# A change to a kernel

A Trainium2 kernel in raw Bass. Each change is traced through the code before it is run; then its result is given, and at the end why.

## The inputs

From the reference program:

~~~python
kernel_name = 'mk_hybrid_d1_jaxref_r8_3c020f'
~~~

The reference program's inputs, by name, type and shape:

~~~text
L0_attn_a_hidden_states: float32 [4, 512, 128]
L0_attn_a_rms1_w: float32 [128]
L0_attn_a_rms2_w: float32 [128]
L0_attn_a_in_proj_w: float32 [128, 512]
L0_attn_a_conv_w: float32 [256, 1, 4]
L0_attn_a_conv_b: float32 [256]
L0_attn_a_x_proj_w: float32 [256, 96]
L0_attn_a_dt_proj_w: float32 [64, 256]
L0_attn_a_dt_proj_b: float32 [256]
L0_attn_a_A_log: float32 [256, 16]
L0_attn_a_D_skip: float32 [256]
L0_attn_a_out_proj_w: float32 [256, 128]
L0_attn_a_router_w: float32 [128, 8]
L0_attn_a_Wg: float32 [8, 128, 512]
L0_attn_a_Wu: float32 [8, 128, 512]
L0_attn_a_Wd: float32 [8, 512, 128]
L0_attn_b_W_dq: float32 [64, 128]
L0_attn_b_W_uq: float32 [128, 64]
L0_attn_b_W_dkv: float32 [64, 128]
L0_attn_b_W_uk: float32 [128, 64]
L0_attn_b_W_uv: float32 [128, 64]
L0_attn_b_W_o: float32 [128, 128]
L0_ffn_w_gate: int32 [384, 128]
L0_ffn_w_up: int32 [384, 128]
L0_ffn_w_down: int32 [128, 384]
~~~

## The kernel

This version passes the check below. Parts that the changes do not touch are left out, as marked.

~~~python
from contextlib import ExitStack
import concourse.bass as bass
from concourse import mybir
F32 = mybir.dt.float32
BF16 = mybir.dt.bfloat16
I32 = mybir.dt.int32
U32 = mybir.dt.uint32
ALU = mybir.AluOpType
ACT = mybir.ActivationFunctionType
AX = mybir.AxisListType.X
P = 128
EPS = 1e-5
NEG = -1.0e38
class Chain:
    def __init__(self, eng, sem):
        self.eng, self.sem, self.n = eng, sem, 0
    def link(self, ins):
        self.n += 1
        ins.then_inc(self.sem, 1)
        self.eng.wait_ge(self.sem, self.n)
def build(nc, x_in, rms1_w, rms2_w, in_proj_w, conv_w, conv_b, x_proj_w, dt_proj_w, dt_proj_b,
          A_log, D_skip, out_proj_w, router_w, Wg, Wu, Wd, W_dq, W_uq, W_dkv, W_uk, W_uv, W_o,
          w_gate, w_up, w_down, out):
    NB, L, D = x_in.shape
    NT = NB * L // P
    TB = L // P
    DI = in_proj_w.shape[1] // 2
    CT = DI // P
    NS = A_log.shape[1]
# ... lines 30 to 36 left out
    NH, HS = 16, D // 16
    HG = 4
    HB = 2
    HL = HB * L
    QS = float(HS) ** -0.5
# ... lines 42 to 46 left out
    with ctx:
        def sb(name, shape, dt=F32):
            return ctx.enter_context(nc.sbuf_tensor(name, shape, dt))
        def sem(name):
            return ctx.enter_context(nc.semaphore(name))
        ps = ctx.enter_context(nc.psum_tensor("ps", [P, 8, 512], F32))
        def bank(k, n=1):
            return ps[:, k, :] if n == 1 else ps[:, k:k + n, :]
# ... lines 55 to 57 left out
        xT = sb("xT", [P, 2, L])
        stats = sb("stats", [P, NT, 6])
        mv = sb("mv", [P, NT, 2])
        small = sb("small", [P, 4, NT])
        ident = sb("ident", [P, P])
        cmask = sb("cmask", [P, L])
        identb = sb("identb", [P, P], BF16)
        kmask = sb("kmask", [P, P], BF16)
        neghalf = sb("neghalf", [P, NT])
        moew = sb("moew", [P, 2, 3, FF])
# ... lines 68 to 78 stand in the diff
        wtok = sb("wtok", [P, NT, NE])
        iota8 = sb("iota8", [P, NE])
        wqq = sb("wqq", [P, D])
        junk_r = sb("junk_r", [P, 2 * TB])
# ... lines 83 to 89 stand in the diff
            n = 1
            for s in shape:
                n *= s
            words = n if dt != BF16 else n // 2
            a = arena[:, at[0]:at[0] + words]
            at[0] += words
            assert at[0] <= ARENA, at[0]
            if dt != F32:
                a = a.bitcast(dt)
            names = " ".join(f"a{i}" for i in range(len(shape)))
            if len(shape) == 1:
                return a
            return a.rearrange(f"p ({names}) -> p {names}", **{f"a{i}": s for i, s in enumerate(shape)})
# ... lines 103 to 114 left out
        sel = carve([2 * NS, P], BF16)
# ... lines 116 to 124 left out
        bc3 = carve([HL], BF16)
# ... lines 126 to 131 left out
        at[0] = scan_from
        bs = carve([2, HL])
# ... lines 134 to 140 stand in the diff
        wflt = carve([3, HID])
        adq, auq, adkv, auk, auv, ao = (carve([P]) for _ in range(6))
# ... lines 143 to 145 left out
        hh = carve([2, FT, L])
        at[0] = 0
# ... lines 148 to 160 stand in the diff
        s_x = [sem(f"x_loaded{b}") for b in range(NB)]
        s_w = sem("mamba_weights_loaded")
# ... lines 163 to 171 left out
        s_wpc = sem("weight_prep_copied")
# ... lines 173 to 183 left out
        s_dts = sem("dt_ready")
        s_bc3 = sem("bc_split_ready")
# ... lines 186 to 191 stand in the diff
        s_dl = sem("delta_ready")
        s_dx = sem("dx_ready")
        s_bps = sem("b_broadcast_done")
        s_cps = sem("c_broadcast_done")
        s_bs = sem("b_copied")
# ... lines 197 to 199 left out
        s_hc = sem("hC_ready")
        s_ys = sem("y_summed")
# ... lines 202 to 226 left out
        s_fd = sem("ffn_down_done")
        s_fa = sem("ffn_added")
# ... lines 229 to 244 stand in the diff
        s_ot = sem("o_copied")
        s_ott = sem("o_transposed")
        s_ya = sem("attn_added")
        block = ctx.enter_context(nc.Block())
        def wait(eng, s, n):
            if not isinstance(n, int) or n > 0:
# ... lines 251 to 256 stand in the diff
                 (w2c[:, :], rms2_w.rearrange("(p o) -> p o", o=1)),
                 (ipw[:, :], in_proj_w), (dtw[0:RK, :], dt_proj_w), (rw[:, :], router_w),
# ... lines 259 to 261 left out
        for e in range(CT):
            rows = x_proj_w[e * P:e * P + P, :]
# ... lines 264 to 267 left out
        def turn(rows, cols=P):
# ... lines 269 to 272 left out
        for src, dst in ((0, wgT), (1, wuT), (2, None)):
# ... lines 274 to 278 left out
        prep += [(turn(QL), auq[:, 0:QL], ident[:], True, auqT[0:QL, :], 0),
                 (turn(P), ao[:, :], ident[:], True, aoT[:, :], 0),
                 (turn(P), adq[0:QL, :], auqT[0:QL, :], False, wqq[:], n0 + 1),
                 (turn(P), auqT[0:QL, :], adq[0:QL, :], False, aqqT[:, :], n0 + 1),
                 (turn(KVL), auk[:, 0:KVL], aqqT[:, :], False, akT[0:KVL, :], n0 + 4),
                 (turn(KVL), auv[:, 0:KVL], aoT[:, :], False, av[0:KVL, :], n0 + 2),
# ... lines 285 to 295 stand in the diff
            sp.sem_inc(s_acc, 2)
            for b in range(NB):
                sp.dma_start(x[:, tiles(b), :], xd[b]).then_inc(s_x[b], 16)
            for dst, src in (
# ... lines 300 to 304 left out
            ):
                sp.dma_start(dst, src).then_inc(s_aw, 16)
            with sp.Fori(0, NE // 2) as pair:
                e0 = pair * 2
                for k in range(2):
                    sp.wait_ge(s_dn, e0 * 4 + 4 * (k + 1))
                    e = e0 + k
                    for i, w in enumerate((Wg, Wu)):
                        sp.dma_start(moew[:, k, i, :],
# ... lines 314 to 319 stand in the diff
            sp.wait_ge(s_out, 16 * NB)
        @block.gpsimd
        def _(pool):
            G = nc.gpsimd
            ch = Chain(pool, s_pch)
            G.memset(ident[:], 0.0)
# ... lines 326 to 333 stand in the diff
            G.affine_select(out=cmask[:, L - P:L], in_=cmask[:, L - P:L], compare_op=ALU.is_ge, fill=NEG,
                            base=0, pattern=[[-1, P]], channel_multiplier=1)
            G.affine_select(out=kmask[:], in_=kmask[:], compare_op=ALU.is_ge, fill=NEG,
                            base=0, pattern=[[1, P]], channel_multiplier=-1)
            G.iota(iota8[:], pattern=[[1, NE]], base=0, channel_multiplier=0,
                   allow_small_or_imprecise_dtypes=True)
# ... lines 340 to 357 stand in the diff
                G.tensor_tensor(small[:, 2, col:col + width], small[:, src, col:col + width],
                                neghalf[:, col:col + width], ALU.pow).then_inc(s_rstd, 1)
            for h in range(HB):
                for c in range(HB):
                    b = HB * h + c
                    powers(5 * h + 2 * c + 1, TB * b, TB)
                    powers(5 * h + 2 * c + 2, TB * b, TB)
                for c in range(HB):
                    pool.wait_ge(s_dl, HB * h + c + 1)
                    G.tensor_tensor(dx[:, :, c * L:c * L + L], delta[:, :, c * L:c * L + L],
                                    xc[:, :, c * L:c * L + L], ALU.mult).then_inc(s_dx, 1)
                pool.wait_ge(s_dx, HB * h + HB)
                with pool.Fori(0, NS // 2) as pair:
                    n0 = pair * 2
                    for k in range(2):
                        n = n0 + (h * NS + k)
                        pool.wait_ge(s_bs, n + 1)
                        for e in range(CT):
                            pool.wait_ge(s_scan, 2 * n + e + 1)
# ... lines 377 to 385 stand in the diff
            ch = Chain(act, s_ach)
            for dst, src in loads:
                act.dma_start(dst, src).then_inc(s_w, 16)
            S.preload_act_table(ACT.Exp)
            act.wait_ge(s_w, 16 * len(loads))
            S.activation(aneg[:, :, :], aneg[:, :, :], ACT.Exp).then_inc(s_aexp, 1)
            act.wait_ge(s_aw, 16 * 9)
            S.copy(wflt[:, :, :], wint[:, :, :]).then_inc(s_wflt, 1)
            for h in range(HB):
                for c in range(HB):
                    b = HB * h + c
                    act.wait_ge(s_tr, b + 1)
                    S.activation(xT[:, c, :], bank(c), ACT.Copy, scale=w1c[:, 0:1]).then_inc(s_xT, 1)
                for c in range(HB):
                    b = HB * h + c
                    banks = ((2, 3, 4, 5), (6, 7, 0, 1))[c]
                    for e in range(CT):
                        act.wait_ge(s_ip, 4 * b + e + 1)
                        S.copy(xip[:, c, e, 4:4 + L], bank(banks[e])).then_inc(s_xi, 1)
                    for e in range(CT):
                        act.wait_ge(s_ip, 4 * b + 2 + e + 1)
                        S.activation(zs[:, e, c * L:c * L + L], bank(banks[2 + e]), ACT.Silu).then_inc(s_zs, 1)
                for c in range(HB):
                    b = HB * h + c
                    for e in range(CT):
                        act.wait_ge(s_cv, 2 * b + e + 1)
                        S.activation(xc[:, e, c * L:c * L + L], bank((2, 6)[c] + e), ACT.Silu,
                                     bias=convb[:, e:e + 1]).then_inc(s_xc, 1)
# ... lines 414 to 437 left out
                for c in range(HB):
                    b = HB * h + c
                    act.wait_ge(s_tr2, b + 1)
                    S.activation(h2T[:, b, :], bank(6 + c), ACT.Copy, scale=w2c[:, 0:1]).then_inc(s_h2T, 1)
                act.wait_ge(s_rx, h + 1)
                S.activation(small_r(h), small_r(h), ACT.Exp).then_inc(s_re, 1)
            act.wait_ge(s_wt, HB)
            S.preload_act_table(ACT.Silu)
            with act.Fori(0, NE // 2) as pair:
                e0 = pair * 2
                for j in range(2 * NB):
                    for f in range(FT):
# ... lines 450 to 452 left out
                        S.activation(sg[:, f % 2, :], bank(f % 2), ACT.Silu).then_inc(s_sg, 1)
            def ffn(p):
                for b in range(NB):
                    q = p * NB + b
                    act.wait_ge(s_ft, q + 1)
                    S.copy(xT[:, b % 2, :], bank(6 + b % 2)).then_inc(s_fxT, 1)
                    for f in range(HT):
                        m = q * HT + f
                        act.wait_ge(s_fg, m + 1)
                        wait(act, s_fh, m - 1)
                        S.activation(fsg[:, m % 2, :], bank(m % 2), ACT.Silu, scale=DQ).then_inc(s_fs, 1)
            ffn(0)
# ... lines 465 to 504 stand in the diff
            V = nc.vector
            ch = Chain(dve, s_dch)
            count = {"var": 0}
            def moments(src, b, n=TB):
# ... lines 509 to 515 left out
            def power(n):
                count["var"] += 1
                n.then_inc(s_var, 1)
                dve.wait_ge(s_rstd, count["var"])
# ... lines 520 to 527 left out
            V.tensor_copy(identb[:], ident[:])
            V.tensor_copy(sel[:, :, :], selr[:, :].unsqueeze(2).to_broadcast([P, 2 * NS, P]))
            for e in range(CT):
                for k in range(DC):
                    V.tensor_scalar(convd[:, e, k, :], ident[:], convw[:, e, k:k + 1], None, ALU.mult)
                last = V.tensor_scalar(dskd[:, e, :], ident[:], dsk[:, e:e + 1], None, ALU.mult)
# ... lines 534 to 549 stand in the diff
                    sl = slice(TB * b, TB * b + TB)
                    dve.wait_ge(s_x[b], 16)
                    moments(x, b)
                    power(V.tensor_scalar(small[:, 1, sl], mv[:, sl, 1], EPS, None, ALU.add))
# ... lines 554 to 566 left out
                for c in range(HB):
                    b = HB * h + c
                    cs = slice(c * L, c * L + L)
                    src = ps[0:96, (5, 1)[c], :]
# ... lines 571 to 577 left out
                for c in range(HB):
# ... lines 579 to 583 left out
                    V.scalar_tensor_tensor(u[:, c, :, :], v[:, c, :, :], -1.0, v[:, c, :, :],
                                           ALU.mult, ALU.min).then_inc(s_v, 1)
                for c in range(HB):
                    b = HB * h + c
                    dve.wait_ge(s_u, b + 1)
                    V.scalar_tensor_tensor(delta[:, :, c * L:c * L + L], v[:, c, :, :], 0.0, u[:, c, :, :],
                                           ALU.max, ALU.add).then_inc(s_dl, 1)
# ... lines 591 to 594 left out
                with dve.Fori(0, NS // 2) as pair:
                    n0 = pair * 2
                    for k in range(2):
                        n = n0 + (h * NS + k)
                        for e in range(CT):
                            dve.wait_ge(s_da, 2 * n + e + 1)
                            dve.wait_ge(s_dbx, 2 * n + e + 5)
                            dve.wait_ge(s_hc, 2 * n + e + 1)
                            V.tensor_tensor_scan(hst[:, e, :], dA[:, k, e, :], dBx[:, k, e, :], 0.0,
                                                 ALU.mult, ALU.add).then_inc(s_scan, 1)
                        dve.wait_ge(s_cps, n + 1)
# ... lines 606 to 616 stand in the diff
                    b = HB * h + c
                    dve.wait_ge(s_op, b + 1)
                    V.tensor_tensor(r[:, tiles(b), :], bank(4 + c).rearrange("p (j d) -> p j d", j=TB),
                                    r[:, tiles(b), :], ALU.add).then_inc(s_r, 1)
                dve.wait_ge(s_r, HB * h + HB)
                sl = slice(2 * TB * h, 2 * TB * h + 2 * TB)
# ... lines 623 to 637 left out
                V.tensor_tensor(sc, lg, m8.unsqueeze(2).to_broadcast([P, NTH, NE]), ALU.subtract).then_inc(s_rx, 1)
# ... lines 639 to 655 left out
            with dve.Fori(0, NE // 2) as pair:
# ... lines 657 to 664 left out
                def add(j):
# ... lines 666 to 680 left out
            def layernorm(b, k, done):
                sl = slice(TB * b, TB * b + TB)
# ... lines 683 to 688 left out
            def ffn(p):
                def head(b):
                    if p == 0:
                        ch.link(V.tensor_tensor(x[:, tiles(b), :], x[:, tiles(b), :], r[:, tiles(b), :], ALU.add))
                    else:
                        dve.wait_ge(s_ya, TB * (b + 1))
                    wait(dve, s_ft, p * NB + b - 1)
                    layernorm(b, b % 2, s_fn)
                def hid(b, f):
# ... lines 698 to 700 left out
                    if f == 0:
                        wait(dve, s_fd, p * NB + b - 1)
                    V.tensor_tensor(fhh[:, b % 2, f, :], fsg[:, m % 2, :], bank(2 + m % 2), ALU.mult).then_inc(s_fh, 1)
                def add(b):
                    q = p * NB + b
                    dve.wait_ge(s_fd, q + 1)
                    V.scalar_tensor_tensor(x[:, tiles(b), :], bank(4 + b % 2).rearrange("p (j d) -> p j d", j=TB),
                                           DQ * DQ, x[:, tiles(b), :], ALU.mult, ALU.add).then_inc(s_fa, 1)
                head(0)
                for b in range(NB):
                    if b + 1 < NB:
                        head(b + 1)
                    for f in range(HT):
                        hid(b, f)
                        if f == 1 and b:
                            add(b - 1)
# ... lines 717 to 766 stand in the diff
            T = nc.tensor
            def mm(o, l, rr, start=True, stop=True):
                return T.matmul(o, l, rr, start=start, stop=stop)
            pe.wait_ge(s_const, 2)
            pe.wait_ge(s_wflt, 1)
            pe.wait_ge(s_aw, 16 * 9)
# ... lines 773 to 779 stand in the diff
                    pe.wait_ge(s_rx, h)
                for c in range(HB):
                    b = HB * h + c
                    pe.wait_ge(s_nb, b + 1)
                    for j in range(TB):
                        last = T.transpose(ps[:, c, j * P:j * P + P], nb[:, c, j, :], ident[:])
                    last.then_inc(s_tr, 1)
                pe.wait_ge(s_xT, HB * h + HB)
                for c in range(HB):
                    banks = ((2, 3, 4, 5), (6, 7, 0, 1))[c]
                    for m in range(4):
                        mm(bank(banks[m]), ipw[:, m * P:m * P + P], xT[:, c, :]).then_inc(s_ip, 1)
# ... lines 792 to 812 left out
                for c in range(HB):
                    b = HB * h + c
                    pe.wait_ge(s_dts, b + 1)
                    for e in range(CT):
                        mm(bank((2, 6)[c] + e), dtw[0:RK, e * P:e * P + P], dts[0:RK, c, :]).then_inc(s_dtp, 1)
                pe.wait_ge(s_v, HB * h + HB)
                pe.wait_ge(s_bc3, HB * h + HB)
# ... lines 820 to 853 stand in the diff
                        for e in range(CT):
                            last = mm(ps[:, 4 + c, j * P:j * P + P], zs[:, e, c * L + j * P:c * L + j * P + P],
# ... lines 856 to 897 left out
            def ffn(p):
# ... lines 899 to 905 left out
                def gate_up(b, f):
                    m = (p * NB + b) * HT + f
                    wait(pe, s_fh, m - 1)
                    mm(bank(m % 2), wgT[:, f * P:f * P + P], xT[:, b % 2, :]).then_inc(s_fg, 1)
                    mm(bank(2 + m % 2), wuT[:, f * P:f * P + P], xT[:, b % 2, :]).then_inc(s_fu, 1)
                def down(b):
                    q = p * NB + b
                    pe.wait_ge(s_fh, q * HT + HT)
                    wait(pe, s_fa, q - 1)
# ... lines 915 to 927 left out
                            down(b - 1)
# ... lines 929 to 1017 stand in the diff
_INS = ["L0_attn_a_" + n for n in _INS] + ["L0_attn_b_" + n for n in
# ... lines 1019 to 1021 left out
def kernel(**inputs):
# ... lines 1023 to 1027 left out
    arrays, args = {}, []
    for name in _INS:
        a = _np.ascontiguousarray(inputs[name])
        arrays[f"in_{name}"] = a
        args.append(nc.dram_tensor(f"in_{name}", a.shape, _mybir.dt.from_np(a.dtype), kind="ExternalInput").ap())
# ... lines 1033 to 1036 left out
~~~

## The check

Each version is built for the chip and then run in the instruction-level simulator with its race detector on. The run must end, and the outputs must be finite and agree with the reference within bounds. A version can fail by a data race, a semaphore race, a deadlock, NaN or inf, wrong values, a read of memory that it has not written, or a refusal by the build. The simulator fills memory that was never written with NaN and refuses most reads of bytes that still belong to an earlier tile.

## Change 1, to the kernel above

~~~diff
--- before.py
+++ after.py
@@ -68,11 +68,8 @@
         wgT = sb("wgT", [P, HID])
         wuT = sb("wuT", [P, HID])
         wdT = sb("wdT", [P, HT, D])
-        wqm = sb("wqm", [P, HG, D])
         mT = sb("mT", [P, D])
         vx = sb("vx", [P, D])
-        hmask = sb("hmask", [P, HG])
-        hone = sb("hone", [P, HG])
         w1c = sb("w1c", [P, 1])
         w2c = sb("w2c", [P, 1])
         rw = sb("rw", [P, NE])
@@ -83,7 +80,7 @@
         rmax = sb("rmax", [P, 2 * TB, 8])
         ridx = sb("ridx", [P, 2 * TB, 8], U32)
         req = sb("req", [P, 2, 2 * TB, NE])
-        ARENA = 35 * 1024
+        ARENA = 38 * 1024
         arena = sb("arena", [P, ARENA])
         at = [0]
         def carve(shape, dt=F32):
@@ -134,7 +131,7 @@
         dA = carve([2, CT, HL])
         dBx = carve([2, CT, HL])
         hst = carve([CT, HL])
-        hC = carve([CT, HL])
+        hC = carve([2, CT, HL])
         assert v_to <= at[0]
         at[0] = scan_from
         wint = carve([3, HID], I32)
@@ -148,13 +145,20 @@
         fsg = carve([2, L])
         fhh = carve([2, HT, L])
         at[0] = 0
-        qm = carve([HG, L])
-        qa = carve([2, HG, L])
-        km = carve([2, HG, L])
-        vv = carve([2, TB, NH, 32])
-        pt = carve([2, HG, L])
-        ot = carve([HG, L])
-        zm = carve([TB, HG, P])
+        QR = 7 * HS
+        MR = QR + 3
+        qq = carve([NB, NH // 2, L], BF16)
+        kk = carve([NB, NH // 2, L], BF16)
+        vv = carve([NB, TB, NH, 32])
+        pt = carve([2, 4, L])
+        ot = carve([4, L])
+        qp = carve([2, 3, L], BF16)
+        qr = carve([2, L])
+        nm = carve([2, TB, 2, NH // 2])
+        nr = carve([2, TB, 2, NH // 2])
+        m3 = carve([2, TB, 2, 3, NH // 2], BF16)
+        mrow = carve([2, L], BF16)
+        onesr = carve([NH // 2, L], BF16)
         junk = carve([2, L])
         rs = carve([TB, NH])
         yn = carve([TB, D])
@@ -186,6 +190,8 @@
         s_dtp = sem("dt_proj_done")
         s_v = sem("softplus_input_ready")
         s_aexp = sem("exp_A_ready")
+        s_ones = sem("ones_placed")
+        s_vv1 = sem("values_cleared")
         s_vv0 = sem("attn_buffers_cleared")
         s_rs = sem("reciprocal_sum_ready")
         s_u = sem("softplus_log_ready")
@@ -229,16 +235,19 @@
         s_an = sem("attn_normalised")
         s_at = sem("attn_transposed")
         s_axT = sem("attn_xT_ready")
-        s_aq = sem("attn_q_done")
-        s_ak = sem("attn_k_done")
+        s_aq = sem("attn_qk_done")
         s_av = sem("attn_v_done")
-        s_qm = sem("q_masked")
-        s_km = sem("k_masked")
+        s_qh = sem("first_part_ready")
+        s_qr = sem("rest_ready")
+        s_qp = sem("parts_ready")
+        s_qk = [sem(f"qk_rows_placed{b}") for b in range(NB)]
         s_vv = sem("v_ready")
         s_s1 = sem("scores_q_major")
         s_mx = sem("row_max_ready")
-        s_zq = sem("q_with_max_done")
-        s_qa = sem("q_with_max_ready")
+        s_m3 = sem("max_parts_ready")
+        s_mt = sem("max_transposed")
+        s_mr = sem("max_rows_ready")
+        s_mp = [sem(f"max_rows_placed{b}") for b in range(NB)]
         s_s2 = sem("scores_k_major")
         s_ex = sem("exp_done")
         s_pv = sem("pv_done")
@@ -251,6 +260,7 @@
                 eng.wait_ge(s, n)
         def tiles(b):
             return slice(TB * b, TB * b + TB)
+        max_rows = bank(7).bitcast(BF16)[0:3 * NH, 0:L]
         def small_r(h):
             return wtok[:, 2 * TB * h:2 * TB * h + 2 * TB, :]
         loads = [(w1c[:, :], rms1_w.rearrange("(p o) -> p o", o=1)),
@@ -285,11 +295,30 @@
                  (turn(P), adkv[0:KVL, :], akT[0:KVL, :], False, mT[:], n0 + 5),
                  (turn(P), adkv[0:KVL, :], av[0:KVL, :], False, vx[:], n0 + 6)]
         NPREP = len(prep)
+        PAIRS, UNITS, LAG = NH // 2, (NH // 4) * TB, 2
+        steps = [("project", 0), ("project", 1)]
+        for a in range(NB * PAIRS + PAIRS + LAG):
+            b, j = divmod(a, PAIRS)
+            if b < NB:
+                steps.append(("maxima", b, j))
+                if j == PAIRS - 1:
+                    steps.append(("place_max", b))
+                if j == 3 and b + 2 < NB:
+                    steps.append(("project", b + 2))
+            for c in (2 * (a - PAIRS - LAG), 2 * (a - PAIRS - LAG) + 1):
+                if 0 <= c < NB * UNITS:
+                    steps.append(("unit", c))
+                    if c % UNITS == UNITS - 1:
+                        steps.append(("finish", c // UNITS))
+        def attend(**parts):
+            for name, *args in steps:
+                if name in parts:
+                    parts[name](*args)
         @block.sync
         def _(sp):
             sp.sem_inc(s_dbx, 4)
             sp.sem_inc(s_scan, 4)
-            sp.sem_inc(s_ys, 2)
+            sp.sem_inc(s_ys, 4)
             sp.sem_inc(s_hc, 2)
             sp.sem_inc(s_hm, 2)
             sp.sem_inc(s_dn, 8)
@@ -314,6 +343,23 @@
                                      w[bass.ds(e, 1), :, :].rearrange("e p f -> (e p) f")).then_inc(s_mw[k], 16)
                     sp.dma_start(moew[:, k, 2, :].rearrange("p (t d) -> p t d", t=FT),
                                  Wd[bass.ds(e, 1), :, :].rearrange("e (t p) d -> p (e t) d", p=P)).then_inc(s_mw[k], 16)
+            sp.wait_ge(s_vv0, 2)
+            for b in range(NB):
+                for r in range(2):
+                    sp.dma_start(kk[64 * r + QR:64 * r + MR, b, :, :], onesr[0:3, :, :]).then_inc(s_ones, 16)
+            def project(b):
+                for w, (dst, parts) in enumerate(((qq, (0, 0, 1, 0, 2, 1, 1)), (kk, (0, 1, 0, 2, 0, 1, 2)))):
+                    sp.wait_ge(s_qp, 2 * (2 * b + w) + 2)
+                    for n, part in enumerate(parts):
+                        for r in range(2):
+                            sp.dma_start(dst[64 * r + HS * n:64 * r + HS * n + HS, b, :, :],
+                                         qp[64 * r:64 * r + 64, w, part, :]).then_inc(s_qk[b], 16)
+            def place_max(b):
+                sp.wait_ge(s_mr, b + 1)
+                for r in range(2):
+                    sp.dma_start(qq[64 * r + QR:64 * r + MR, b, :, :],
+                                 mrow[3 * PAIRS * r:3 * PAIRS * (r + 1), b % 2, :]).then_inc(s_mp[b], 16)
+            attend(project=project, place_max=place_max)
             for b in range(NB):
                 sp.wait_ge(s_fa, NB + b + 1)
                 sp.dma_start(od[b], x[:, tiles(b), :]).then_inc(s_out, 16)
@@ -326,8 +372,6 @@
             G.memset(selr[:, :], 0.0)
             G.memset(cmask[:], 0.0)
             G.memset(kmask[:], 0.0)
-            G.memset(hmask[:], 0.0)
-            G.memset(hone[:], 0.0)
             ch.link(G.memset(neghalf[:], -0.5))
             G.affine_select(out=ident[:], in_=ident[:], compare_op=ALU.not_equal, fill=1.0, base=0,
                             pattern=[[-1, P]], channel_multiplier=1).then_inc(s_const, 1)
@@ -340,18 +384,6 @@
             for q in range(3):
                 ch.link(G.affine_select(out=selr[:, :], in_=selr[:, :], compare_op=ALU.not_equal, fill=1.0,
                                         base=-2 * NS * q, pattern=[[-1, 2 * NS]], channel_multiplier=1))
-            for g in range(4):
-                sl = slice(32 * g, 32 * g + 32)
-                ch.link(G.memset(hmask[sl, :], 1.0))
-                ch.link(G.affine_select(out=hmask[sl, :], in_=hmask[sl, :], compare_op=ALU.is_ge, fill=0.0,
-                                        base=0, pattern=[[-HS, HG]], channel_multiplier=1))
-                ch.link(G.affine_select(out=hmask[sl, :], in_=hmask[sl, :], compare_op=ALU.is_ge, fill=0.0,
-                                        base=HS - 1, pattern=[[HS, HG]], channel_multiplier=-1))
-                ch.link(G.affine_select(out=hone[sl, 0:HG - 1], in_=hone[sl, 0:HG - 1], compare_op=ALU.not_equal,
-                                        fill=1.0, base=-HS, pattern=[[-HS, HG - 1]], channel_multiplier=1))
-                ch.link(G.affine_select(out=hone[sl, HG - 1:HG], in_=hone[sl, HG - 1:HG],
-                                        compare_op=ALU.not_equal, fill=1.0, base=0,
-                                        pattern=[[-HS, 1]], channel_multiplier=1))
             pool.sem_inc(s_const, 1)
             def powers(n, col, width, src=1):
                 pool.wait_ge(s_var, n)
@@ -377,9 +409,32 @@
                             G.tensor_tensor(dBx[:, k, e, :], dx[:, e, :], bs[:, k, :],
                                             ALU.mult).then_inc(s_dbx, 1)
                 powers(5 * h + 5, 2 * TB * h, 2 * TB)
-            for p in range(3):
+            def ffn_powers(p):
                 for b in range(NB):
                     powers(5 * HB + NB * p + b + 1, TB * b, TB)
+            ffn_powers(0)
+            def project(b):
+                powers(5 * HB + NB + b + 1, TB * b, TB)
+                for w in range(2):
+                    n = 2 * b + w
+                    pool.wait_ge(s_qr, n + 1)
+                    if b:
+                        pool.wait_ge(s_qk[b - 1], 16 * 14 * (w + 1))
+                    G.tensor_copy(qp[:, w, 1, :], qr[:, w, :]).then_inc(s_qp, 1)
+                    pool.wait_ge(s_qp, 2 * n + 1)
+                    G.tensor_tensor(qp[:, w, 2, :], qr[:, w, :], qp[:, w, 1, :], ALU.subtract).then_inc(s_qp, 1)
+            def place_max(b):
+                k = b % 2
+                pool.wait_ge(s_mx, (b + 1) * NH * TB)
+                wait(pool, s_mt, b - 1)
+                src, rest = nm[:, k, :, :, :], nr[:, k, :, :, :]
+                first, second, third = (m3[:, k, :, :, c, :] for c in range(3))
+                ch.link(G.tensor_copy(first, src))
+                ch.link(G.tensor_tensor(rest, src, first, ALU.subtract))
+                ch.link(G.tensor_copy(second, rest))
+                G.tensor_tensor(third, rest, second, ALU.subtract).then_inc(s_m3, 1)
+            attend(project=project, place_max=place_max)
+            ffn_powers(2)
         @block.scalar
         def _(act):
             S = nc.scalar
@@ -465,40 +520,33 @@
             def project(b):
                 act.wait_ge(s_at, b + 1)
                 S.copy(xT[:, b % 2, :], bank(7)).then_inc(s_axT, 1)
-                act.wait_ge(s_aq, b + 1)
-                for i in range(HG):
-                    S.activation(qm[:, i, :], bank(7), ACT.Copy, scale=hmask[:, i:i + 1]).then_inc(s_qm, 1)
-                act.wait_ge(s_ak, b + 1)
-                for i in range(HG):
-                    S.activation(km[:, b % 2, i, :], bank(7), ACT.Identity, scale=hmask[:, i:i + 1],
-                                 bias=hone[:, i:i + 1]).then_inc(s_km, 1)
+                for w in range(2):
+                    act.wait_ge(s_aq, 2 * b + w + 1)
+                    if b:
+                        act.wait_ge(s_qk[b - 1], 16 * 14 * (w + 1))
+                    S.copy(qp[:, w, 0, :], bank(7)).then_inc(s_qh, 1)
                 act.wait_ge(s_av, b + 1)
-                S.copy(vv[:, b % 2, :, :, 0:HS], bank(7).rearrange("p (t h d) -> p t h d", t=TB, d=HS)).then_inc(s_vv, 1)
-            def with_max(b):
-                for i in range(HG):
-                    act.wait_ge(s_zq, HG * b + i + 1)
-                    S.copy(qa[:, b % 2, i, :], bank(7)).then_inc(s_qa, 1)
-            def exps(b, i):
-                for kt in range(TB):
-                    m = (b * HG + i) * TB + kt
-                    if m >= 2:
-                        act.wait_ge(s_pv, m - 1)
-                    for g in range(4):
-                        act.wait_ge(s_s2, 4 * m + g + 1)
-                        S.activation(pt[:, kt % 2, g, kt * P:L], ps[:, g, kt * P:L], ACT.Exp).then_inc(s_ex, 1)
-                act.wait_ge(s_pv, (b * HG + i + 1) * TB)
-                wait(act, s_ott, b * TB if i == 0 else 0)
-                S.copy(ot[:, i, :], bank(6)).then_inc(s_ot, 1)
+                S.copy(vv[:, b, :, :, 0:HS], bank(7).rearrange("p (t h d) -> p t h d", t=TB, d=HS)).then_inc(s_vv, 1)
+            def place_max(b):
+                act.wait_ge(s_mt, b + 1)
+                if b >= 2:
+                    act.wait_ge(s_mp[b - 2], 32)
+                S.copy(mrow[0:3 * NH, b % 2, :], max_rows).then_inc(s_mr, 1)
+            def unit(c):
+                kt = c % TB
+                wait(act, s_pv, c - 1)
+                for q in range(2):
+                    act.wait_ge(s_s2, 2 * c + q + 1)
+                    S.activation(pt[:, c % 2, 2 * q:2 * q + 2, kt * P:L], ps[:, 2 * q:2 * q + 2, kt * P:L],
+                                 ACT.Exp).then_inc(s_ex, 1)
+                if kt == TB - 1:
+                    b, n = c // UNITS, c // TB
+                    act.wait_ge(s_pv, c + 1)
+                    wait(act, s_ott, b * TB)
+                    S.copy(ot[:, n % 4, :], bank(6)).then_inc(s_ot, 1)
             act.wait_ge(s_fa, NB)
-            project(0)
-            with_max(0)
-            for b in range(NB):
-                if b + 1 < NB:
-                    project(b + 1)
-                for i in range(HG):
-                    exps(b, i)
-                if b + 1 < NB:
-                    with_max(b + 1)
+            act.wait_ge(s_vv0, 2)
+            attend(project=project, place_max=place_max, unit=unit)
             ffn(1)
         @block.vector
         def _(dve):
@@ -534,16 +582,13 @@
             last.then_inc(s_dconst, 1)
             for n, (src, _, _, _, dst, _) in enumerate(prep):
                 dve.wait_ge(s_wp, n + 1)
-                if n == NPREP - 2:
-                    V.tensor_scalar(dst, src, QS, None, ALU.mult).then_inc(s_wpc, 1)
+                if n in (NPREP - 2, NPREP - 6):
+                    V.tensor_scalar(dst.rearrange("p (r d j) -> p j r d", r=2, d=HS),
+                                    src.rearrange("p (j r d) -> p j r d", r=2, d=HS),
+                                    QS if n == NPREP - 2 else 1.0,
+                                    None, ALU.mult).then_inc(s_wpc, 1)
                 else:
                     V.tensor_copy(dst, src).then_inc(s_wpc, 1)
-            V.memset(wqm[:, :, :], 0.0).then_inc(s_wpc, 1)
-            dve.wait_ge(s_wpc, NPREP + 1)
-            for i in range(HG):
-                V.tensor_copy(wqm[:, i, :].rearrange("p (g w) -> p g w", w=32)[:, :, HS * i:HS * i + HS],
-                              wqq[:].rearrange("p (g w) -> p g w", w=32)[:, :, HS * i:HS * i + HS]
-                              ).then_inc(s_wpc, 1)
             for h in range(HB):
                 for c in range(HB):
                     b = HB * h + c
@@ -606,11 +651,11 @@
                         for e in range(CT):
                             dve.wait_ge(s_scan, 2 * n + e + 5)
                             dve.wait_ge(s_ys, 2 * n + e + 1)
-                            V.tensor_tensor(hC[:, e, :].rearrange("p (c l) -> p c l", c=HB),
+                            V.tensor_tensor(hC[:, k, e, :].rearrange("p (c l) -> p c l", c=HB),
                                             hst[:, e, :].rearrange("p (c l) -> p c l", c=HB),
                                             bank(4, 2), ALU.mult).then_inc(s_hc, 1)
                 for e in range(CT):
-                    dve.wait_ge(s_ys, 2 * NS * (h + 1) + e + 1)
+                    dve.wait_ge(s_ys, 2 * NS * (h + 1) + e + 3)
                     V.tensor_tensor(zs[:, e, :].rearrange("p (c l) -> p c l", c=HB), bank(2 * e, 2),
                                     zs[:, e, :].rearrange("p (c l) -> p c l", c=HB), ALU.mult).then_inc(s_yg, 1)
                 for c in range(HB):
@@ -717,50 +762,41 @@
                 add(NB - 1)
             ffn(0)
             dve.wait_ge(s_fa, NB)
-            V.memset(vv[:, :, :, :, :], 0.0)
-            ch.link(V.memset(zm[:, :, :, :], 0.0))
-            for k in range(2):
-                last = V.memset(vv[:, k, :, :, HS:HS + 1], 1.0)
-            last.then_inc(s_vv0, 1)
-            def norm(b):
+            last = V.memset(vv[:, :, :, :, :].rearrange("p b t h w -> p (b t h) w"), 0.0)
+            V.memset(onesr[:, :, :], 1.0).then_inc(s_vv0, 1)
+            last.then_inc(s_vv1, 1)
+            dve.wait_ge(s_vv1, 1)
+            V.memset(vv[:, :, :, :, :].rearrange("p b t h w -> p (b t h) w")[:, :, HS:HS + 1], 1.0).then_inc(s_vv0, 1)
+            def project(b):
                 wait(dve, s_at, b - 1)
                 layernorm(b, b % 2, s_an)
-            def maxima(b, i):
+                for w in range(2):
+                    dve.wait_ge(s_qh, 2 * b + w + 1)
+                    wait(dve, s_qp, 2 * (2 * b + w - 2) + 2)
+                    V.tensor_tensor(qr[:, w, :], bank(7), qp[:, w, 0, :], ALU.subtract).then_inc(s_qr, 1)
+            def maxima(b, j):
                 for qt in range(TB):
-                    for g in range(4):
-                        m = ((b * HG + i) * TB + qt) * 4 + g
-                        w = (qt + 1) * P
+                    w = (qt + 1) * P
+                    for r in range(2):
+                        m = ((b * PAIRS + j) * TB + qt) * 2 + r
                         dve.wait_ge(s_s1, m + 1)
-                        if b and i == 0 and qt == 0 and g == 0:
-                            dve.wait_ge(s_zq, HG * b)
-                        col = 32 * g + HS * ((i + 1) % HG)
+                        if b >= 2 and m % (2 * PAIRS * TB) == 0:
+                            dve.wait_ge(s_m3, b - 1)
                         wait(dve, s_mx, m - 1)
-                        V.tensor_tensor_reduce(out=junk[:, m % 2, 0:w], in0=ps[:, 4 + m % 2, 0:w], in1=cmask[:, L - w:L],
-                                               scale=-1.0, scalar=3.0e38, op0=ALU.add, op1=ALU.min,
-                                               accum_out=zm[:, qt, i, col:col + 1]).then_inc(s_mx, 1)
+                        V.tensor_tensor_reduce(out=junk[:, m % 2, 0:w], in0=ps[:, 4 + m % 2, 0:w],
+                                               in1=cmask[:, L - w:L], scale=-1.0, scalar=3.0e38,
+                                               op0=ALU.add, op1=ALU.min,
+                                               accum_out=nm[:, b % 2, qt, r, j:j + 1]).then_inc(s_mx, 1)
             def finish(b):
                 for qt in range(TB):
                     dve.wait_ge(s_ott, b * TB + qt + 1)
-                    o4 = bank(7).rearrange("p (i g w) -> p i g w", i=HG, g=4)
-                    V.reciprocal(rs[:, qt, :].rearrange("p (i g) -> p i g", i=HG), o4[:, :, :, HS]).then_inc(s_rs, 1)
+                    o = bank(7).rearrange("p (h w) -> p h w", w=32)
+                    V.reciprocal(rs[:, qt, :], o[:, :, HS]).then_inc(s_rs, 1)
                     dve.wait_ge(s_rs, b * TB + qt + 1)
-                    yv = yn[:, qt, :].rearrange("p (g i d) -> p i g d", g=4, i=HG)
-                    for i in range(HG):
-                        last = V.tensor_tensor(
-                            yv[:, i, :, :], o4[:, i, :, 0:HS],
-                            rs[:, qt, HG * i:HG * i + HG].unsqueeze(2).to_broadcast([P, 4, HS]), ALU.mult)
-                    ch.link(last)
+                    ch.link(V.tensor_tensor(yn[:, qt, :].rearrange("p (h d) -> p h d", d=HS), o[:, :, 0:HS],
+                                            rs[:, qt, :].unsqueeze(2).to_broadcast([P, NH, HS]), ALU.mult))
                     V.tensor_tensor(x[:, TB * b + qt, :], x[:, TB * b + qt, :], yn[:, qt, :], ALU.add).then_inc(s_ya, 1)
-            norm(0)
-            for i in range(HG):
-                maxima(0, i)
-            for b in range(NB):
-                if b + 1 < NB:
-                    norm(b + 1)
-                for i in range(HG):
-                    if b + 1 < NB:
-                        maxima(b + 1, i)
-                finish(b)
+            attend(project=project, maxima=maxima, finish=finish)
             ffn(1)
         @block.tensor
         def _(pe):
@@ -773,7 +809,7 @@
             for n, (o, l, rr, turned, _, need) in enumerate(prep):
                 wait(pe, s_wpc, max(need, n - 7))
                 (T.transpose(o, l, rr) if turned else mm(o, l, rr)).then_inc(s_wp, 1)
-            pe.wait_ge(s_wpc, NPREP + 1 + HG)
+            pe.wait_ge(s_wpc, NPREP)
             pe.wait_ge(s_dconst, 1)
             for h in range(HB):
                 if h:
@@ -820,34 +856,35 @@
                 for e in range(CT):
                     for c in range(HB):
                         mm(bank(2 * e + c), dskd[:, e, :], xc[:, e, c * L:c * L + L], stop=False)
-                def broadcast(bk, row, done):
+                def ysum(k, e, stop):
                     for c in range(HB):
-                        last = mm(bank(bk + c), sel[0:96, row, :], bc3[0:96, c * L:c * L + L])
-                    last.then_inc(done, 1)
-                def ysum(e, stop):
-                    for c in range(HB):
-                        last = mm(bank(2 * e + c), ident[:], hC[:, e, c * L:c * L + L], start=False, stop=stop)
+                        last = mm(bank(2 * e + c), ident[:], hC[:, k, e, c * L:c * L + L], start=False, stop=stop)
                     last.then_inc(s_ys, 1)
-                broadcast(6, 0, s_bps)
-                broadcast(4, NS, s_cps)
-                with pe.Fori(1, NS, 1) as n:
+                def row(n):
+                    return sel[0:96, bass.ds(n, 1), :].rearrange("p o q -> p (o q)")
+                def state(n, k):
                     gn = n + h * NS
                     pe.wait_ge(s_bs, gn)
                     for c in range(HB):
-                        last = mm(bank(6 + c), sel[0:96, bass.ds(n, 1), :].rearrange("p o q -> p (o q)"),
-                                  bc3[0:96, c * L:c * L + L])
+                        last = mm(bank(6 + c), row(n), bc3[0:96, c * L:c * L + L])
                     last.then_inc(s_bps, 1)
-                    pe.wait_ge(s_hc, 2 * gn + 1)
-                    ysum(0, False)
                     pe.wait_ge(s_hc, 2 * gn + 2)
                     for c in range(HB):
-                        last = mm(bank(4 + c), sel[0:96, bass.ds(n + NS, 1), :].rearrange("p o q -> p (o q)"),
-                                  bc3[0:96, c * L:c * L + L])
+                        last = mm(bank(4 + c), row(n + NS), bc3[0:96, c * L:c * L + L])
                     last.then_inc(s_cps, 1)
-                    ysum(1, False)
+                    for e in range(CT):
+                        ysum(1 - k, e, False)
+                for bk, r0, done in ((6, 0, s_bps), (4, NS, s_cps)):
+                    for c in range(HB):
+                        last = mm(bank(bk + c), sel[0:96, r0, :], bc3[0:96, c * L:c * L + L])
+                    last.then_inc(done, 1)
+                state(1, 1)
+                with pe.Fori(1, NS // 2) as pair:
+                    for k in range(2):
+                        state(pair * 2 + k, k)
+                pe.wait_ge(s_hc, 2 * NS * (h + 1) + 2)
                 for e in range(CT):
-                    pe.wait_ge(s_hc, 2 * NS * (h + 1) + 1 + e)
-                    ysum(e, True)
+                    ysum(1, e, True)
                 pe.wait_ge(s_yg, 2 * h + 2)
                 for c in range(HB):
                     for j in range(TB):
@@ -929,89 +966,80 @@
                 down(NB - 1)
             ffn(0)
             pe.wait_ge(s_fa, NB)
+            bank7_read = [None]
+            def bank7(reader, count):
+                if bank7_read[0]:
+                    for s, n in bank7_read[0]:
+                        pe.wait_ge(s, n)
+                bank7_read[0] = list(zip(reader, count))
             def project(b):
                 pe.wait_ge(s_an, b + 1)
-                wait(pe, s_qa, HG * b)
-                wait(pe, s_ya, TB * (b - 1))
+                bank7((s_axT,), (b + 1,))
                 for j in range(TB):
                     last = T.transpose(ps[:, 7, j * P:j * P + P], nb[:, b % 2, j, :], ident[:])
                 last.then_inc(s_at, 1)
-                pe.wait_ge(s_axT, b + 1)
-                mm(bank(7), wqq[:], xT[:, b % 2, :]).then_inc(s_aq, 1)
-                pe.wait_ge(s_qm, HG * b + HG)
-                mm(bank(7), mT[:], xT[:, b % 2, :]).then_inc(s_ak, 1)
-                pe.wait_ge(s_km, HG * b + HG)
+                for w, weight in enumerate((wqq, mT)):
+                    bank7((s_qh, s_qr), (2 * b + w + 1,) * 2)
+                    mm(bank(7), weight[:], xT[:, b % 2, :]).then_inc(s_aq, 1)
+                bank7((s_vv,), (b + 1,))
                 for j in range(TB):
                     last = mm(ps[:, 7, j * P:j * P + P], xT[:, b % 2, j * P:j * P + P], vx[:])
                 last.then_inc(s_av, 1)
-            def query_major(b, i):
+            def maxima(b, j):
+                if j == 0:
+                    pe.wait_ge(s_qk[b], 16 * 28)
                 for qt in range(TB):
-                    for g in range(4):
-                        m = ((b * HG + i) * TB + qt) * 4 + g
-                        gs = slice(32 * g, 32 * g + 32)
+                    for r in range(2):
+                        m = ((b * PAIRS + j) * TB + qt) * 2 + r
+                        rows = slice(64 * r, 64 * r + QR)
                         wait(pe, s_mx, m - 1)
-                        mm(ps[:, 4 + m % 2, 0:(qt + 1) * P], qm[gs, i, qt * P:qt * P + P],
-                           km[gs, b % 2, i, 0:(qt + 1) * P]).then_inc(s_s1, 1)
-            def with_max(b):
-                pe.wait_ge(s_mx, (b + 1) * HG * TB * 4)
-                pe.wait_ge(s_vv, b + 1)
-                for i in range(HG):
-                    wait(pe, s_qa, HG * b + i)
-                    mm(bank(7), wqm[:, i, :], xT[:, b % 2, :], stop=False)
-                    for qt in range(TB):
-                        last = mm(ps[:, 7, qt * P:qt * P + P], zm[:, qt, i, :], ident[:], start=False,
-                                  stop=(qt == TB - 1))
-                    last.then_inc(s_zq, 1)
-            def key_major(b, i):
-                def scores(kt):
-                    m = (b * HG + i) * TB + kt
-                    for g in range(4):
-                        gs = slice(32 * g, 32 * g + 32)
-                        wait(pe, s_ex, 4 * (m - 1) + g + 1)
-                        mm(ps[:, g, kt * P:L], km[gs, b % 2, i, kt * P:kt * P + P],
-                           qa[gs, b % 2, i, kt * P:L], stop=False)
-                    for g in range(4):
-                        mm(ps[:, g, kt * P:kt * P + P], identb[:], kmask[:], start=False).then_inc(s_s2, 1)
-                def values(kt):
-                    m = (b * HG + i) * TB + kt
-                    pe.wait_ge(s_ex, 4 * (m + 1))
-                    if kt == 0:
-                        wait(pe, s_ot, b * HG + i)
-                    for g in range(4):
-                        last = mm(ps[32 * g:32 * g + 32, 6, kt * P:L], vv[:, b % 2, kt, HG * g + i, :],
-                                  pt[:, kt % 2, g, kt * P:L], start=(kt == 0), stop=(kt == TB - 1))
-                    last.then_inc(s_pv, 1)
-                scores(0)
-                for kt in range(TB):
-                    if kt + 1 < TB:
-                        scores(kt + 1)
-                    values(kt)
+                        mm(ps[:, 4 + m % 2, 0:(qt + 1) * P], qq[rows, b, j, qt * P:qt * P + P],
+                           kk[rows, b, j, 0:(qt + 1) * P]).then_inc(s_s1, 1)
+            def place_max(b):
+                pe.wait_ge(s_m3, b + 1)
+                bank7((s_mr,), (b + 1,))
+                for qt in range(TB):
+                    last = T.transpose(max_rows[:, qt * P:qt * P + P],
+                                       m3[:, b % 2, qt, :, :, :].rearrange("p r c j -> p (r c j)"), identb[:])
+                last.then_inc(s_mt, 1)
+            def scores(c):
+                b, u, kt = c // UNITS, c // TB % 4, c % TB
+                if c % UNITS == 0:
+                    pe.wait_ge(s_mp[b], 32)
+                for q in range(2):
+                    wait(pe, s_ex, 2 * (c - 1) + q + 1)
+                    for r in range(2):
+                        rows = slice(64 * r, 64 * r + MR)
+                        mm(ps[:, 2 * q + r, kt * P:L], kk[rows, b, 2 * u + q, kt * P:kt * P + P],
+                           qq[rows, b, 2 * u + q, kt * P:L], stop=False)
+                    for r in range(2):
+                        last = mm(ps[:, 2 * q + r, kt * P:kt * P + P], identb[:], kmask[:], start=False)
+                    last.then_inc(s_s2, 1)
+            def values(c):
+                b, u, kt = c // UNITS, c // TB % 4, c % TB
+                pe.wait_ge(s_ex, 2 * c + 2)
+                if kt == 0:
+                    wait(pe, s_ot, c // TB)
+                for g in range(4):
+                    last = mm(ps[32 * g:32 * g + 32, 6, kt * P:L], vv[:, b, kt, 4 * u + g, :],
+                              pt[:, c % 2, g, kt * P:L], start=(kt == 0), stop=(kt == TB - 1))
+                last.then_inc(s_pv, 1)
+            def unit(c):
+                if c % UNITS == 0:
+                    scores(c)
+                if c % UNITS != UNITS - 1:
+                    scores(c + 1)
+                values(c)
             def finish(b):
-                pe.wait_ge(s_ot, HG * (b + 1))
+                pe.wait_ge(s_ot, 4 * (b + 1))
                 for qt in range(TB):
-                    wait(pe, s_ya, b * TB + qt)
-                    if qt == 0:
-                        wait(pe, s_vv, min(b + 2, NB))
-                    for i in range(HG):
-                        last = T.transpose(ps[:, 7, i * P:i * P + P], ot[:, i, qt * P:qt * P + P], ident[:])
+                    bank7((s_ya,), (b * TB + qt + 1,))
+                    for u in range(4):
+                        last = T.transpose(ps[:, 7, u * P:u * P + P], ot[:, u, qt * P:qt * P + P], ident[:])
                     last.then_inc(s_ott, 1)
-            pe.wait_ge(s_vv0, 1)
-            project(0)
-            for i in range(HG):
-                query_major(0, i)
-            with_max(0)
-            for b in range(NB):
-                if b + 1 < NB:
-                    project(b + 1)
-                pe.wait_ge(s_qa, HG * (b + 1))
-                for i in range(HG):
-                    if b + 1 < NB:
-                        query_major(b + 1, i)
-                    key_major(b, i)
-                finish(b)
-                if b + 1 < NB:
-                    pe.wait_ge(s_ya, TB * (b + 1))
-                    with_max(b + 1)
+            pe.wait_ge(s_vv0, 2)
+            pe.wait_ge(s_ones, 16 * 2 * NB)
+            attend(project=project, maxima=maxima, place_max=place_max, unit=unit, finish=finish)
             ffn(1)
 _INS = ["hidden_states", "rms1_w", "rms2_w", "in_proj_w", "conv_w", "conv_b", "x_proj_w", "dt_proj_w",
         "dt_proj_b", "A_log", "D_skip", "out_proj_w", "router_w", "Wg", "Wu", "Wd"]
~~~

### Trace

**Step 1. The hunks in order.**
- SBUF: `wqm`, `hmask`, `hone` go. `ARENA` becomes 38*1024 words. `hC` gains a slot dimension of 2.
- Attention carve: `qm/qa/km/zm` go. `qq, kk, qp, qr, nm, nr, m3, mrow, onesr` arrive, and `vv` becomes per batch.
- Semaphores: `s_ones, s_vv1, s_qh, s_qr, s_qp, s_qk[b], s_m3, s_mt, s_mr, s_mp[b]` arrive.
- `max_rows`, a bf16 view of bank 7. A `steps` list drives every engine.
- SP: `s_ys` starts at 4. DMAs place `qq`/`kk` rows, ones and maxima.
- Pool: masks removed, splitting of q/k and of the maxima added.
- ACT: `project`, `place_max`, `unit`.
- DVE: permuted weight copies, `hC` slots, memsets, `qr`, maxima into `nm`, `finish`.
- PE: `state`, `ysum(k, e, ...)`, the `bank7` guard, 56- and 59-row matmuls.

**Step 2. Shapes and space.** `bank(4, 2)` is matched with `p (c l)`, so L=512, TB=4, HS=8, NB=4, PAIRS=8, UNITS=16, QR=56, MR=59. Attention words: `qq`, `kk`, `vv` 8192 each, `pt` 4096, `ot` 2048, `qp` 1536, `qr` 1024, `nm`+`nr` 256, `m3` 192, `mrow` 512, `onesr` 2048, `junk` 1024, `rs` 64, `yn` 512. The sum is 37888 of 38912 words, so 4096 bytes remain. `hC` adds 2048 words where the arena grew 3072. The whole SBUF total cannot be formed from the printed lines.

**Step 3. The scan's double buffer.** DVE at n, e waits `s_ys, 2 * n + e + 1`. With 4 pre-added, that needs 2(n-2)+e+1 real sums, so slot k was read for n-2. The final wait `2 * NS * (h + 1) + e + 3` needs 2NS(h+1)+e-1 sums: for e=0 the last e=0 sum, for e=1 all of them. On PE, `state(1, 1)` waits `s_hc` 2gn+2, which is 2gn real products, then sums slot 0. The middle trip n=2, k=0 sums slot 1. The end sums slot 1 for n=NS-1. Banks 4/5 are refilled only after products n-1. Can it block? DVE's product n-1 needs sum n-3, done in `state(n-2)`. The counts agree.

**Step 4. Weights and head order.** The eight appended prep entries put `wqq` at NPREP-6 and `mT` at NPREP-2, matching the tuple. Columns become r*64+d*8+j for head 2j+r. A source of 64 partitions by 512 flattens as (d, j, l), the order of `dst[..8 rows.., b, :, :]`. Bank 2q+r in `scores` is head 4u+2q+r = 4u+g, matching `vv[:, b, kt, 4 * u + g, :]` and the `(h w)` view in `finish`. The seven part products pair (0,0),(0,1),(1,0),(0,2),(2,0),(1,1),(1,2). Values hold.

**Step 5. Row tiles and bank 7.** Operands start at partition 0 or 64. Maxima with r=0 and r=1 go to banks 4 and 5, scores to banks 2q and 2q+1, so row tiles of one pair never share a bank. The bf16 transpose writes bf16 in whole aligned 128-element runs, a legal form by the Trainium skill's PSUM page, and ACT may read bf16 there. `bank7` waits for the last reader. ACT's copy and DVE's subtract of one bank are ordered by `s_qh`, so they do not collide.

**Step 6. Steps and deadlock.** The order is project 0, 1; maxima(0,0..3); project 2; maxima(0,4..7); place_max 0. Units 0, 1 come at a=10, project 3 at a=11, place_max 1 at a=15, finish 0 at a=17, units 62, 63 and finish 3 at a=41. Every engine keeps this order. Pool waits `s_mx` 64(b+1), and maxima count 8*4*2=64 per batch. `unit(c)` waits `s_pv` c-1, freeing `pt[c%2]`. `values` at kt=0 waits `s_ot`, set by ACT at kt=3 of the unit before. No cycle appears.

**Step 7. Written before read.** `kk` ones: `s_ones` 128 is the total of 8 DMAs, and SP waits `s_vv0` 2, which covers `onesr`. `vv`: ACT waits `s_vv0` 2, and the next `bank7` call waits `s_vv` before any unit of that batch. Rows 59..63 stay unwritten and no slice reads them. `mrow` is reused only after `s_mp[b-2]` 32, a full total. `nm` at b=2 waits `s_m3` 1. `m3`/`nr` wait `s_mt` b-1. All ordered.

**Step 8. The reuse of `qp`.** `qp` has one slot per w, shared by all batches. For b=1, w=0, ACT runs `act.wait_ge(s_qk[b - 1], 16 * 14 * (w + 1))`, which is `s_qk[0] >= 224`, then overwrites `qp[:, 0, 0, :]`. Pool does the same before parts 1 and 2. What raises `s_qk[0]`? SP issues 14 DMAs from w=0 (7 parts by 2 halves) and 14 from w=1, all with `.then_inc(s_qk[b], 16)`, to a total of 448.

Is the w=1 group held until the w=0 group has landed? Its only guard is `sp.wait_ge(s_qp, 2 * (2 * b + w) + 2)`, for w=1 `s_qp >= 4`. Pool's parts for b=0, w=1 wait only `s_qr` 2, because `if b:` skips the `s_qk` wait. PE's mT matmul waits `s_qh` and `s_qr` of w=0, neither of them a DMA completion. So all 28 DMAs can be in flight together.

**Step 9. Can queue order save the 224?** They share the SP queue, but the Trainium skill's DMA page says completion is not FIFO per issuing engine, and that two in-flight DMAs sharing one semaphore let the later one's increments fill the count for the earlier. Thirteen w=0 DMAs plus one w=1 DMA give 224 while a w=0 DMA is still reading `qp[:, 0, ...]`. HWDGE also posts its 16-k increments at once: slowest dims 64 and 8 give k=8, so 8 arrive before any data. The count of 224 can therefore be met by different increments. The overwrite is then unordered with the DMA's read, a data race as consequence. For w=1 the wait is 448, the full total, and sound.

**Step 10. Could another wait order ACT behind the w=0 DMAs?** Before that wait ACT passed `s_at` 2 and `s_aq` 3. `s_aq` 3 comes from PE after `s_axT` 2 and, earlier, `s_vv` 1. PE's first wait on `s_qk[0]`, 448, stands in `maxima(0, 0)`, after project(1). Nothing closes it.

**Step 11. Weighing.** Steps 3 to 7 close. The fault is the partial wait of 224 on a semaphore that a second in-flight group also raises, first met in project(1). The ambiguous wait comes before the overwrite it leaves unordered, so a semaphore race ranks above the data race. The remaining doubt is whether the detector takes one queue's DMAs as ordered, which the printed rules speak against. The forecast is a semaphore race on `s_qk[0]`.

Verdict before the run: it fails with a semaphore race (chance of passing: 33 in 100).

### Result

The version failed with a semaphore race.

~~~text
SemaphoreRace: Activation (I-968) waits for semaphore $182 qk_rows_placed0 >= 224, which can be met by SP (I-115) (incremented it to 16), SP (I-116) (incremented it to 32), SP (I-117) (incremented it to 48), SP (I-118) (incremented it to 64), SP (I-119) (incremented it to 80), SP (I-120) (incremented it to 96), SP (I-121) (incremented it to 112), SP (I-122) (incremented it to 128), SP (I-123) (incremented it to 144), SP (I-124) (incremented it to 160), SP (I-125) (incremented it to 176), SP (I-126) (incremented it to 192), SP (I-127) (incremented it to 208), SP (I-128) (incremented it to 224) and also by SP (I-119) (incremented it to 80), SP (I-120) (incremented it to 96), SP (I-121) (incremented it to 112), SP (I-122) (incremented it to 128), SP (I-123) (incremented it to 144), SP (I-124) (incremented it to 160), SP (I-125) (incremented it to 176), SP (I-126) (incremented it to 192), SP
~~~

## Trying a fix

Steps 8 and 9 found this fault: `s_qk[0]` is `qk_rows_placed0`, the Activation wait is the 224, and the message's second list starts at I-119 (80), so it lacks I-115 to I-118. The rest is cut. Pool's wait has the same slip.

~~~diff
--- before.py
+++ after.py
@@ -241,5 +241,5 @@
         s_qr = sem("rest_ready")
         s_qp = sem("parts_ready")
-        s_qk = [sem(f"qk_rows_placed{b}") for b in range(NB)]
+        s_qk = [[sem(f"qk_rows_placed{b}_{w}") for w in range(2)] for b in range(NB)]
         s_vv = sem("v_ready")
         s_s1 = sem("scores_q_major")
@@ -354,5 +354,5 @@
                         for r in range(2):
                             sp.dma_start(dst[64 * r + HS * n:64 * r + HS * n + HS, b, :, :],
-                                         qp[64 * r:64 * r + 64, w, part, :]).then_inc(s_qk[b], 16)
+                                         qp[64 * r:64 * r + 64, w, part, :]).then_inc(s_qk[b][w], 16)
             def place_max(b):
                 sp.wait_ge(s_mr, b + 1)
@@ -420,5 +420,5 @@
                     pool.wait_ge(s_qr, n + 1)
                     if b:
-                        pool.wait_ge(s_qk[b - 1], 16 * 14 * (w + 1))
+                        pool.wait_ge(s_qk[b - 1][w], 16 * 14)
                     G.tensor_copy(qp[:, w, 1, :], qr[:, w, :]).then_inc(s_qp, 1)
                     pool.wait_ge(s_qp, 2 * n + 1)
@@ -524,5 +524,5 @@
                     act.wait_ge(s_aq, 2 * b + w + 1)
                     if b:
-                        act.wait_ge(s_qk[b - 1], 16 * 14 * (w + 1))
+                        act.wait_ge(s_qk[b - 1][w], 16 * 14)
                     S.copy(qp[:, w, 0, :], bank(7)).then_inc(s_qh, 1)
                 act.wait_ge(s_av, b + 1)
@@ -988,5 +988,6 @@
             def maxima(b, j):
                 if j == 0:
-                    pe.wait_ge(s_qk[b], 16 * 28)
+                    for w in range(2):
+                        pe.wait_ge(s_qk[b][w], 16 * 14)
                 for qt in range(TB):
                     for r in range(2):
~~~

Each semaphore now counts only the 14 DMAs of one `w` in one batch, so 224 is its full total and no other increment can meet it. ACT and Pool wait for exactly the readers of the slot they overwrite, and PE waits for both groups. Four more semaphores are needed; `$182` leaves room under 256 unless left-out lines take much. A later fault may still have been hidden, but steps 3 to 7 found none. Chance of passing: 82 in 100.

The patched version passed the check.

The run confirms that 14 DMAs per semaphore pass the check, though not on a chip. The patch cures the fault in ACT and Pool and costs four semaphores. "exactly the readers" is false: the wait covers all 14 DMAs of a `w`, of which six read part 0, which ACT overwrites; DVE's and Pool's reads have other waits. No run tested ACT's and Pool's hunks apart.

## Why change 1 failed

The deciding rule is on the Trainium skill's DMA page: in-flight DMAs that share a semaphore can fill each other's count, so a count that another unordered DMA can help fill does not prove the reads done. Before the change no DMA read these values: ACT wrote `qm` and `km` for PE, ordered by compute semaphores. On a chip, ACT or Pool could overwrite `qp` under a DMA still reading it (not run).

The trace in hindsight. The forecast of a semaphore race was right.

Step 8 overstates one detail: "wait only `s_qr` 2". That holds among the printed waits for Pool's copy of b=0, w=1, but its subtract also waits `pool.wait_ge(s_qp, 2 * n + 1)`, that is 3, and `powers` waits `s_var` earlier. None of these is a DMA completion, so the conclusion stands.

Step 11's doubt about queue order is settled: the checker does not take the increments of those DMAs as ordered. Step 9's example of thirteen w=0 DMAs plus one w=1 DMA is too simple for a chip: within one ring a later write comes after an earlier read, so where all these DMAs use the same rings, a finished w=1 DMA comes after the w=0 reads. Its other point carries the chip case: with k=8, the 28 DMAs post 8 each at once, which is 224 before any data need have moved. The data race in step 9 is a consequence, removed in the patched version. Step 2 rightly left the SBUF total open, since it rests on left-out lines.

To carry over. When a change reuses a buffer behind a DMA semaphore, compare the awaited count with everything that can raise that semaphore before the wait; a partial total shared by two unordered groups of DMAs proves neither group finished.
